# Gated cross-attention, top-2 mixture of experts and feed-forward block on 2048 tokens

A Trainium2 kernel in raw Bass, and a series of changes to it. Each change is traced through the code, then its result is given.

The kernel gives each engine its own instruction stream and orders them with counting semaphores such as `dve_s`, `act_xbT` and `ln_var`. Its first PE loop runs `NG + 3` = 7 skewed iterations over four groups of 512 tokens: it transposes normalised rows, computes scores, attends to the context and computes router logits. Scores use columns 0 to 255 of `bank[2]` and logits the columns from 256; attention results use `bank[4]` and `bank[5]`, and the `xbT` transposes use `bank[6]` and `bank[7]`. Meanwhile ScalarE and Pool split expert weights into `EH` and `EL`, through a ring of four slots in `ES`. Later phases run the expert blocks, then a second sequence of matrix layers with weights split into a rounded and a low part.

## The inputs

The reference program's inputs, by name, type and shape:

~~~text
x: float32 [2, 1024, 256]
ctx_1024: float32 [2, 64, 256]
g_xattn: float32 [2]
g_ffn: float32 [2]
L0_xattn_Wq: float32 [256, 256]
L0_xattn_bq: float32 [256]
L0_xattn_Wk: float32 [256, 256]
L0_xattn_bk: float32 [256]
L0_xattn_Wv: float32 [256, 256]
L0_xattn_bv: float32 [256]
L0_ffn_gate_w: float32 [256, 16]
L0_ffn_w1: float32 [16, 256, 128]
L0_ffn_w3: float32 [16, 256, 128]
L0_ffn_w2: float32 [16, 128, 256]
L1_xattn_W: float32 [256, 512]
L1_xattn_b: float32 [256]
L1_ffn_w1_w: float32 [1024, 256]
L1_ffn_w1_s: float32 [1024]
L1_ffn_w2_w: float32 [1024, 256]
L1_ffn_w2_s: float32 [1024]
L1_ffn_h1_w: float32 [1024, 1024]
L1_ffn_h1_s: float32 [1024]
L1_ffn_h2_w: float32 [1024, 1024]
L1_ffn_h2_s: float32 [1024]
L1_ffn_w3_w: float32 [256, 1024]
L1_ffn_w3_s: float32 [256]
~~~

## The kernel

This version passes the check below. Parts that the changes do not touch are left out, as marked.

~~~python
from contextlib import ExitStack
import concourse.bass as bass
from concourse import mybir
F32 = mybir.dt.float32
F32R = mybir.dt.float32r
I32 = mybir.dt.int32
U32 = mybir.dt.uint32
F16 = mybir.dt.float16
ALU = mybir.AluOpType
ACT = mybir.ActivationFunctionType
AX = mybir.AxisListType
P = 128
D = 256
DK = D // P
T = 2048
NT = T // P
TG = 4
GN = TG * P
NG = NT // TG
NB = 2
KEYS = 64
E = 16
H = 128
TOPK = 2
F = 1024
FK = F // P
PANEL = 512
NPAN = FK + 2 * 2 * FK + DK * FK * P // PANEL
EXP_COLS = DK * 2 * H + D
EPS = 1e-5
NBLK = T * TOPK // P + E
LATE = 16
C_BQ, C_BK, C_S1, C_S2, C_H1, C_H2, C_N = 0, 2, 4, 12, 20, 28, 36
R_BV, R_B1, R_S3, R_G, R_N = 0, 256, 512, 768, 772
K_TRI, K_R = 0, P
K_B = K_R + P
K_E = K_B + NBLK
K_TOK = K_E + E
K_SEG = K_TOK + NT
K_N = K_SEG + E * NT
class Chain:
    def __init__(self, eng, sem):
        self.eng, self.sem, self.n = eng, sem, 0
    def __call__(self, ins):
        self.n += 1
        ins.then_inc(self.sem, 1)
    def done(self):
        self.eng.wait_ge(self.sem, self.n)
    def restart(self):
        self.done()
        self.eng.sem_clear(self.sem)
        self.n = 0
def flamingo_kernel(nc, x, ctxT, cols, rows, wq, wkT, wvT, gate, experts, w1T, w2T, panels, consts, identity, out):
    with ExitStack() as ctx:
        at = [nc.sbuf_base + (-nc.sbuf_base) % 32]
        def place(name, shape, dt=F32, offset=None):
            size = 4
            for n in shape[1:]:
                size *= n
            if offset is None:
                offset = at[0]
                at[0] += size + -size % 32
            return nc.alloc_sbuf_tensor_at(name, shape, dt, offset=offset), offset + size
        def psum(name):
            return ctx.enter_context(nc.psum_tensor(name, [P, 512], F32))
        def sem(name):
            return ctx.enter_context(nc.semaphore(name))
# ... lines 68 to 74 left out
        X, _ = place("X", [P, NT, D])
# ... lines 76 to 94 left out
        LN = 4
# ... lines 96 to 111 left out
        def over(start, end):
            top = [start]
            def put(name, shape, dt=F32):
                size = 2 if dt == F16 else 4
                for n in shape[1:]:
                    size *= n
                offset = top[0]
                top[0] += size + -size % 32
                assert top[0] <= end, (name, top[0], end)
                return nc.alloc_sbuf_tensor_at(name, shape, dt, offset=offset)
            return put
        e_off = w_end - 4 * LATE * PANEL
        put = over(e_off, b_end)
        EH, EL = put("EH", [P, E * EXP_COLS], F32R), put("EL", [P, E * EXP_COLS], F32R)
# ... lines 126 to 137 left out
        QK = put("QK", [P, DK, P])
        qkrow = put("qkrow", [1, NB, TG, KEYS])
        V = put("V", [KEYS, NB, D])
        csum = put("csum", [P, DK * NB])
        xb = put("xb", [P, NG, TG, D])
        NES = 4
        ES = put("ES", [P, NES, EXP_COLS])
        put = over(xt_off, sg_off)
        xaT, xbT = put("xaT", [P, DK, GN]), put("xbT", [P, DK, GN])
        put = over(sg_off, xn_off)
        pr = put("pr", [P, 2, TG, KEYS])
# ... lines 149 to 177 left out
        STAGES = 4
# ... lines 179 to 189 left out
        LG = TG * KEYS
# ... lines 191 to 205 left out
        dve_den, pe_pT, act_pT, pe_o, dve_x1 = (sem(n) for n in ("dve_den", "pe_pT", "act_pT", "pe_o", "dve_x1"))
        pe_xbT, act_xbT, dve_res = sem("pe_xbT"), sem("act_xbT"), sem("dve_res")
        pe_lg, dve_lt, act_lt, dve_both, pe_rank = (sem(n) for n in ("pe_lg", "dve_lt", "act_lt", "dve_both", "pe_rank"))
        dve_oh, pe_perm, dve_perm = sem("dve_oh"), sem("pe_perm"), sem("dve_perm")
# ... lines 210 to 221 left out
        xb_dram = nc.dram_tensor("xb_dram", (T, D), F32, kind="Internal").ap()
        ys_dram = nc.dram_tensor("ys_dram", (NBLK * P, D), F32, kind="Internal").ap()
        KEY_LOADS, OTHER_LOADS = 5, 6
        BODY = 8
# ... lines 226 to 240 left out
        def panel_stage(c):
            c %= STAGES
            return stage[:, c, :] if c < 2 else stage2[:, c - 2, :]
        def panel_place(w):
            if w < NPAN - LATE:
                return Wr[:, w * PANEL:(w + 1) * PANEL]
            return Wlo[:, w % 2, :]
        def hold(eng, i):
            if not isinstance(i, int):
                eng.sem_inc(held, 1)
        def tiles(g):
            return lambda j: X[:, bass.ds(g * TG + j, 1), :].rearrange("p a d -> p (a d)")
        def group(g):
            return X[:, bass.ds(g * TG, TG), :]
        @block.sync
        def _(eng):
            def load_expert(e):
                if e >= NES:
                    eng.wait_ge(pool_el, e - NES + 1)
                eng.dma_start(ES[:, e % NES, :], experts[e]).then_inc(dma_exp[e % NES], 16)
# ... lines 261 to 276 left out
            for g in range(NG):
# ... lines 278 to 280 left out
                eng.dma_start(xb_dram.rearrange("(t p) d -> p t d", p=P)[:, g * TG:(g + 1) * TG, :],
                              xb[:, g, :, :]).then_inc(dma_xb, 16)
            def sp_block(i, c):
                whole = isinstance(i, int)
# ... lines 285 to 294 left out
            def ys_blocks(i):
                return ys_dram.rearrange("(b p) d -> b p d", p=P)[i]
# ... lines 297 to 303 left out
            def store_result(g):
                if g < NG - 1:
                    eng.wait_ge(f_out, g + 1)
                    eng.dma_start(out_tiles[:, g * TG:(g + 1) * TG, :], outb[:, :, :]).then_inc(f_dma, 16)
                    return
                for q in range(2):
                    eng.wait_ge(f_out, g + q + 1)
                    eng.dma_start(out_tiles[:, g * TG + 2 * q:g * TG + 2 * q + 2, :],
                                  outb[:, 2 * q:2 * q + 2, :]).then_inc(f_dma, 16)
# ... lines 313 to 337 left out
            def factors(which, g):
                eng.wait_ge(ln_var[which], g + 1)
                if not (isinstance(g, int) and g == 0):
                    eng.wait_ge(ln_done[which], TG * g)
                eng.tensor_tensor(rstd[:, which, :], veps[:, which, :], mhalf[:, :], ALU.pow).then_inc(ln_rstd[which], 1)
                eng.wait_ge(ln_rstd[which], 2 * g + 1)
                eng.tensor_tensor(nmr[:, which, :], nmean[:, which, :], rstd[:, which, :],
                                  ALU.mult).then_inc(ln_rstd[which], 1)
            done = [0]
            def split_low(n):
                for e in range(done[0], min(E, done[0] + n)):
                    eng.wait_ge(act_eh, e + 1)
                    eng.tensor_tensor(EL[:, e * EXP_COLS:(e + 1) * EXP_COLS], ES[:, e % NES, :],
                                      EH[:, e * EXP_COLS:(e + 1) * EXP_COLS].bitcast(F32),
                                      ALU.subtract).then_inc(pool_el, 1)
                done[0] += n
# ... lines 354 to 379 left out
            def add_row(g):
                eng.wait_ge(ln_done[2], TG * (g + 1))
                b = g // (NG // NB)
                eng.tensor_tensor(group(g), group(g), crow[:, b:b + 1, :].to_broadcast([P, TG, D]),
                                  ALU.add).then_inc(n_row, 1)
# ... lines 385 to 393 left out
            def late_panels(first, last):
                for w in range(first, last):
                    eng.wait_ge(dma_pan[w % 2], 16 * (NPAN // STAGES + w // 2 + 1))
                    eng.tensor_copy(Wr[:, (NPAN - LATE + w) * PANEL:(NPAN - LATE + w + 1) * PANEL],
                                    stage[:, w % 2, :]).then_inc(pool_late, 1)
# ... lines 399 to 405 left out
            def low_panels(g, first, last):
                with eng.Fori(first // 2, last // 2) as j:
                    for b in range(2):
                        eng.wait_ge(dma_pan[b], (g * (NPAN // 2) + j) * 16 + (NPAN // STAGES + LATE // 2 + 1) * 16)
                        eng.wait_ge(lo_used, g * NPAN + 2 * j + (b + 1))
                        eng.tensor_tensor(Wlo[:, b, :], stage[:, b, :],
                                          Wr[:, bass.ds((2 * j + b) * PANEL, PANEL)].bitcast(F32),
                                          ALU.subtract).then_inc(lo_ready, 1)
            def add_residual(g):
                eng.wait_ge(f_w3r, 2 * g + 3)
                eng.tensor_tensor(outb[:, :, :], outb[:, :, :], group(g), ALU.add).then_inc(f_out, 1)
            def front(g):
                gather_rows(g)
                factors(2, g)
                add_row(g)
# ... lines 421 to 442 left out
            def make_next(j):
                if make and j < TG:
                    make(j)
                    made[j] = own.n
# ... lines 447 to 461 left out
        def normalise(eng, src, dst, which, g):
            eng.wait_ge(ln_rstd[which], 2 * g + 2)
            hold(eng, g)
            for j in range(TG):
                ins = eng.activation(dst(j), src(j), ACT.Identity, bias=nmr[:, which, j:j + 1],
                                     scale=rstd[:, which, j:j + 1])
                ins.then_inc(ln_done[which], 1)
        @block.vector
        def _(eng):
            own = Chain(eng, dve_own)
            eng.wait_ge(dma_x, 16)
            statistics(eng, own, tiles(0), 0, 0)
            eng.wait_ge(dma_k, 16 * KEY_LOADS)
            own(eng.reduce_sum(csum[:, :], ctxTs[:, :, :].rearrange("p k (b n) -> p (k b) n", b=NB), AX.X))
# ... lines 476 to 486 left out
            def rest_of_setup():
                eng.wait_ge(dma_w, 16 * OTHER_LOADS)
                eng.wait_ge(pe_setup, 4)
                own(eng.tensor_copy(V[:, :, :], bank[7][0:KEYS, :].rearrange("p (b d) -> p b d", b=NB)))
                eng.wait_ge(act_setup, 3)
                own(eng.tensor_scalar(w3s[:, :], bank[6][:, 0:D], tg[:, 3:4], None, ALU.mult))
                own(eng.tensor_scalar(crow[:, :, :], bank[3][:, :].rearrange("p (b d) -> p b d", b=NB), tg[:, 1:2],
                                      None, ALU.mult))
                own.done()
                eng.memset(diff[:, :], 0.0).then_inc(dve_setup, 1)
                own(eng.tensor_copy(W1h[:, :, :], W1s[:, :, :]))
                own.done()
                own(eng.tensor_tensor(W1l[:, :, :], W1s[:, :, :], W1h[:, :, :].bitcast(F32), ALU.subtract))
            def scores_shifted(g):
                eng.wait_ge(pe_s, g + 1)
                sc = bank[2][:, 0:TG * KEYS].rearrange("p (t n) -> p t n", t=TG)
                own(eng.reduce_max(mx[:, :], sc, AX.X))
                own.done()
                eng.tensor_tensor(pr[:, g % 2, :, :], sc, mx[:, :].unsqueeze(2).to_broadcast([P, TG, KEYS]),
                                  ALU.subtract).then_inc(dve_s, 1)
            def weights_sum(g):
                eng.wait_ge(act_p, g + 1)
                own(eng.reduce_sum(den[:, :], pr[:, g % 2, :, :], AX.X))
                own.done()
                own(eng.reciprocal(den[:, :], den[:, :]))
                own.done()
                own(eng.tensor_scalar(coef[:, :], den[:, :], tg[:, 0:1], None, ALU.mult))
                own.done()
            def attended(g):
                def make(j):
                    eng.wait_ge(pe_o, 2 * g + j // 2 + 1)
                    own(eng.scalar_tensor_tensor(tiles(g)(j), bank[4 + j // 2][:, (j % 2) * D:(j % 2 + 1) * D],
                                                 coef[:, j:j + 1], tiles(g)(j), ALU.mult, ALU.add))
                statistics(eng, own, tiles(g), 1, g, make)
            def residual(g):
                eng.wait_ge(ln_done[1], TG * (g + 1))
                own(eng.scalar_tensor_tensor(group(g), xb[:, g, :, :], tg[:, 2:3], group(g), ALU.mult, ALU.add))
            c_r, c_b = kc[:, K_R:K_R + P], kc[:, K_B:K_B + NBLK]
            c_e, c_tok, c_seg = kc[:, K_E:K_E + E], kc[:, K_TOK:K_TOK + NT], kc[:, K_SEG:K_SEG + E * NT]
            def logits_shifted(g):
                eng.wait_ge(pe_lg, g + 1)
                lg = bank[2][:, LG:LG + TG * E].rearrange("p (t e) -> p t e", t=TG)
                ts = slice(g * TG, (g + 1) * TG)
                own(eng.reduce_max(mxr[:, ts], lg, AX.X))
                own.done()
                eng.tensor_tensor(lt[:, ts, :], lg, mxr[:, ts].unsqueeze(2).to_broadcast([P, TG, E]),
                                  ALU.subtract).then_inc(dve_lt, 1)
# ... lines 534 to 556 left out
            for k in range(NG + 3):
                if 1 <= k <= NG:
                    weights_sum(k - 1)
                if k + 1 < NG:
                    eng.wait_ge(dma_x, 16 * (k + 2))
                    statistics(eng, own, tiles(k + 1), 0, k + 1)
                if k >= 3:
                    logits_shifted(k - 3)
# ... lines 565 to 642 left out
            def low_x(i, b):
                eng.wait_ge(b_xh, i + 1)
                eng.tensor_tensor(bxl[:, b, :, :], bank[b][:, 0:DK * P].rearrange("p (k n) -> p k n", k=DK),
                                  bxh[:, b, :, :].bitcast(F32), ALU.subtract).then_inc(b_xl, 1)
            def product(i, b):
                eng.wait_ge(b_si, i + 1)
                eng.tensor_tensor(bh[:, b, :], bank[2 + b][:, H:2 * H], bsg[:, b, :], ALU.mult).then_inc(b_h, 1)
            def low_h(i, b):
                eng.wait_ge(b_hh, i + 1)
                eng.tensor_tensor(bhl[:, b, :], bank[4 + b][:, 0:P], bhh[:, b, :].bitcast(F32),
                                  ALU.subtract).then_inc(b_hl, 1)
            def check_panel(w, c, rounded):
                eng.wait_ge(act_pan, w + 1)
                eng.scalar_tensor_tensor(panel_stage(c), panel_stage(c), 1.0, rounded.bitcast(F32), ALU.mult,
                                         ALU.not_equal, accum_out=diff[:, bass.ds(w, 1)]).then_inc(dve_pan, 1)
# ... lines 658 to 675 left out
            def x2(g):
                def make(j):
                    eng.wait_ge(dma_yg[j], 16 * TOPK * g + 16 * TOPK)
                    for r, src in enumerate((xn, y2)):
                        if r:
                            own.done()
                        w = wtop[:, bass.ds(g * TG + j, 1), r:r + 1].rearrange("p a b -> p (a b)")
                        own(eng.scalar_tensor_tensor(tiles(g)(j), src[:, j, :], w, tiles(g)(j), ALU.mult, ALU.add))
                statistics(eng, own, tiles(g), 2, g, make)
            def low3(g):
                for k in range(DK):
                    eng.wait_ge(n_h3, DK * g + k + 1)
                    ins = eng.tensor_tensor(xTl[:, k, :], bank[6 + k][:, :], xTh[:, k, :].bitcast(F32), ALU.subtract)
                    if k < DK - 1:
                        own(ins)
                ins.then_inc(n_l3, 1)
            def x3(g):
                def make(j):
                    if j % 2 == 0:
                        eng.wait_ge(n_row, g + 1)
                        eng.wait_ge(n_p1, 2 * g + j // 2 + 1)
                        rows_ = X[:, bass.ds(g * TG + j, 2), :].rearrange("p a d -> p (a d)")
                        own(eng.scalar_tensor_tensor(rows_, bank[6 + j // 2][:, :], tg[:, 1:2], rows_, ALU.mult, ALU.add))
                statistics(eng, own, tiles(g), 3, g, make)
            def low4(g):
                for k in range(DK):
                    eng.wait_ge(n_h4, DK * g + k + 1)
                    ins = eng.tensor_tensor(xTl[:, k, :], bank[6 + k][:, :], xTh[:, k, :].bitcast(F32), ALU.subtract)
                    if k < DK - 1:
                        own(ins)
                ins.then_inc(n_l4, 1)
            def ffn(g, more):
                g3 = 3 * g
                for m in range(FK + 1):
                    if m < FK:
                        eng.wait_ge(f_act[m], g3 + 2)
                        eng.scalar_tensor_tensor(sg[:, m % 3, :], bank[2 * (m % 2) + 1][:, :], colv[:, C_S2 + m:C_S2 + m + 1],
                                                 sg[:, m % 3, :], ALU.mult, ALU.mult).then_inc(f_h[m], 1)
                    if m > 0:
                        eng.wait_ge(f_hh[m - 1], g + 1)
                        eng.tensor_tensor(hA[1][:, m - 1, :], sg[:, (m - 1) % 3, :], hA[0][:, m - 1, :].bitcast(F32),
                                          ALU.subtract).then_inc(f_hl[m - 1], 1)
                for layer, h in ((1, hB), (2, hA)):
                    for m in range(FK):
                        if layer == 1 and m == 0:
                            eng.wait_ge(f_dma, 16 * g + 16)
                        r = (8 * layer + m) % 3
                        eng.wait_ge(f_act[m], g3 + (layer + 2))
                        own(eng.tensor_copy(h[0][:, m, :], sg[:, r, :]))
                        own.done()
                        eng.tensor_tensor(h[1][:, m, :], sg[:, r, :], h[0][:, m, :].bitcast(F32),
                                          ALU.subtract).then_inc(f_hl[m], 1)
                        if more and layer == 1 and m == 1:
                            x2(g + 1)
                        if more and layer == 1 and m == 7:
                            low3(g + 1)
                        if more and layer == 2 and m == 2:
                            x3(g + 1)
                if more:
                    low4(g + 1)
                for q in range(2):
                    eng.wait_ge(f_w3[q], g + 1)
                    ins = eng.tensor_tensor(outb[:, 2 * q:2 * q + 2, :], bank[4 + q][:, :].rearrange("p (t d) -> p t d", t=2),
                                            w3s[:, :].unsqueeze(1).to_broadcast([P, 2, D]), ALU.mult)
                    ins.then_inc(f_w3r, 1)
                    if not more:
                        half = slice(2 * q, 2 * q + 2)
                        eng.wait_ge(f_w3r, 2 * g + q + 2)
                        eng.tensor_tensor(outb[:, half, :], outb[:, half, :], X[:, g * TG + 2 * q:g * TG + 2 * q + 2, :],
                                          ALU.add).then_inc(f_out, 1)
                own.restart()
            x2(0)
            low3(0)
            x3(0)
            low4(0)
            own.restart()
            with eng.Fori(0, NG - 1) as g:
                ffn(g, True)
            ffn(NG - 1, False)
        @block.scalar
        def _(eng):
            own = Chain(eng, act_own)
            def norm(src, dst, which, g):
                normalise(eng, src, dst, which, g)
            done = [0]
            def split_high(n):
                for e in range(done[0], min(E, done[0] + n)):
                    eng.wait_ge(dma_exp[e % NES], 16 * (e // NES + 1))
                    eng.activation(EH[:, e * EXP_COLS:(e + 1) * EXP_COLS], ES[:, e % NES, :],
                                   ACT.Copy).then_inc(act_eh, 1)
                done[0] += n
            norm(tiles(0), lambda j: xa[:, 0, j, :], 0, 0)
            eng.wait_ge(pe_setup, 1)
            for d in range(DK):
                eng.activation(kT[:, d, :], bank[0][:, d * P:(d + 1) * P], ACT.Identity,
                               bias=colv[:, C_BK + d:C_BK + d + 1]).then_inc(act_setup, 1)
            def empty(dst, b, ready, n, done_sem):
                eng.wait_ge(ready, n)
                for k in range(DK):
                    ins = eng.activation(dst[:, k, :], bank[b + k][:, :], ACT.Copy)
                    ins.then_inc(done_sem, 1)
            for k in range(NG + 3):
                if k < NG:
                    empty(xaT, 0, pe_xaT, k + 1, act_xaT)
                if 1 <= k <= NG:
                    eng.wait_ge(pe_pT, k)
                    eng.activation(pT[:, :], bank[3][0:KEYS, :], ACT.Copy).then_inc(act_pT, 1)
                if 2 <= k < NG + 2:
                    norm(tiles(k - 2), lambda j: xb[:, k - 2, j, :], 1, k - 2)
                if k >= 3:
                    rows_ = lt[:, (k - 3) * TG:(k - 2) * TG, :]
                    eng.wait_ge(dve_lt, k - 2)
                    eng.activation(rows_, rows_, ACT.Exp).then_inc(act_lt, 1)
                split_high(1)
                if k + 1 < NG:
                    if k >= 1:
                        eng.wait_ge(pe_xaT, k)
                    norm(tiles(k + 1), lambda j: xa[:, (k + 1) % 2, j, :], 0, k + 1)
                if 2 <= k < NG + 2:
                    empty(xbT, 6, pe_xbT, k - 1, act_xbT)
                if k < NG:
                    eng.wait_ge(dve_s, k + 1)
                    eng.activation(pr[:, k % 2, :, :], pr[:, k % 2, :, :], ACT.Exp).then_inc(act_p, 1)
                if k == 0:
                    eng.wait_ge(pe_setup, 4)
                    eng.activation(tg[:, :], bank[6][:, D:D + 4], ACT.Tanh).then_inc(act_setup, 1)
                split_high({NG: 0, NG + 1: E}.get(k, 2))
            def high_x(i, b):
                eng.wait_ge(b_tx, i + 1)
                eng.activation(bxh[:, b, :, :].rearrange("p k n -> p (k n)"), bank[b][:, 0:DK * P],
                               ACT.Copy).then_inc(b_xh, 1)
            def silu(i, b):
                eng.wait_ge(b_gu, i + 1)
                eng.activation(bsg[:, b, :], bank[2 + b][:, 0:H], ACT.Silu).then_inc(b_si, 1)
            def high_h(i, b):
                eng.wait_ge(b_th, i + 1)
                eng.activation(bhh[:, b, :], bank[4 + b][:, 0:P], ACT.Copy).then_inc(b_hh, 1)
            def rows_out(i, b, c4):
                eng.wait_ge(b_y, i + 1)
                eng.wait_ge(dma_ys[c4 % 4], 16 * (i // 4) + 16 if isinstance(i, int) else 4 * (i - c4) + 16 * (c4 // 4) + 16)
                eng.activation(yb[:, c4 % 4, :], bank[6 + b][:, 0:D], ACT.Copy).then_inc(b_ye, 1)
            def round_panel(w, c):
                eng.wait_ge(dma_pan[c % STAGES], 16 * (w // STAGES) + 16 if isinstance(w, int)
                            else 4 * (w - c) + 16 * (c // STAGES) + 16)
                dst = panel_place(w) if isinstance(w, int) else Wr[:, bass.ds(w * PANEL, PANEL)]
                if isinstance(w, int) and w >= NPAN - LATE + 2:
                    eng.wait_ge(dve_pan, w - 1)
                hold(eng, w)
                eng.activation(dst, panel_stage(c), ACT.Copy).then_inc(act_pan, 1)
            def act_block(i, c):
                whole = isinstance(i, int)
                if not whole or i + 1 < NBLK:
                    high_x(i + 1, (c + 1) % 2)
                if not whole or i in range(NPAN):
                    round_panel(i, c)
                if not whole or 0 <= i < NBLK:
                    silu(i, c % 2)
                if not whole or 1 <= i <= NBLK:
                    high_h(i - 1, (c - 1) % 2)
                if not whole or 2 <= i <= NBLK + 1:
                    rows_out(i - 2, c % 2, c - 2)
            eng.activation(unused[:, :], ones[:, 0:1], ACT.Silu)
            blocks(eng, act_block, NBLK + 1)
            def norm3(g):
                norm(tiles(g), lambda j: xn[:, j, :], 2, g)
            def norm4(g):
                norm(tiles(g), lambda j: xn[:, j, :], 3, g)
            def high(g, ready, done_sem):
                eng.wait_ge(ready, g + 1)
                for k in range(DK):
                    eng.activation(xTh[:, k, :], bank[6 + k][:, :], ACT.Copy).then_inc(done_sem, 1)
            def ffn(g, more):
                g3 = 3 * g
                for m in range(FK + 1):
                    if m < FK:
                        eng.wait_ge(f_pe[m], g3 + 1)
                        if m < 3:
                            eng.wait_ge(f_hl[m + 5], g3 + 1)
                        else:
                            eng.wait_ge(f_hl[m - 3], g3 + 1 + 1)
                        eng.activation(sg[:, m % 3, :], bank[2 * (m % 2)][:, :], ACT.Silu,
                                       scale=colv[:, C_S1 + m:C_S1 + m + 1]).then_inc(f_act[m], 1)
                    if m > 0:
                        eng.wait_ge(f_h[m - 1], g + 1)
                        eng.activation(hA[0][:, m - 1, :], sg[:, (m - 1) % 3, :], ACT.Copy).then_inc(f_hh[m - 1], 1)
                for layer, c in ((1, C_H1), (2, C_H2)):
                    for m in range(FK):
                        eng.wait_ge(f_pe[m], g3 + (layer + 1))
                        if m < 3:
                            eng.wait_ge(f_hl[m + 5], g3 + layer + 1)
                        else:
                            eng.wait_ge(f_hl[m - 3], g3 + (layer + 1) + 1)
                        eng.activation(sg[:, (8 * layer + m) % 3, :], bank[m % 4][:, :], ACT.Gelu,
                                       scale=colv[:, c + m:c + m + 1]).then_inc(f_act[m], 1)
                        if more and layer == 1 and m == 3:
                            norm3(g + 1)
                        if more and layer == 1 and m == 7:
                            high(g + 1, n_T, n_h3)
                        if more and layer == 2 and m == 4:
                            norm4(g + 1)
                if more:
                    high(g + 1, n_T4, n_h4)
            norm3(0)
            high(0, n_T, n_h3)
            norm4(0)
            high(0, n_T4, n_h4)
            with eng.Fori(0, NG - 1) as g:
                ffn(g, True)
            ffn(NG - 1, False)
        @block.tensor
        def _(eng):
            mm = eng.matmul
            def three(dst, lhs, rhs, first, last):
                mm(dst, lhs[0], rhs[1], start=first, stop=False)
                mm(dst, lhs[1], rhs[0], start=False, stop=False)
                return mm(dst, lhs[0], rhs[0], start=False, stop=last)
            eng.wait_ge(dma_k, 16 * KEY_LOADS)
            eng.wait_ge(pool_const, 1)
            for d in range(DK):
                for k in range(DK):
                    ins = mm(bank[0][:, d * P:(d + 1) * P], WkT[:, k, d * P:(d + 1) * P], ctxTs[:, k, :],
                             start=k == 0, stop=k == DK - 1)
            ins.then_inc(pe_setup, 1)
            eng.wait_ge(act_setup, 2)
            for c in range(DK):
                for k in range(DK):
                    mm(bank[4][:, c * P:(c + 1) * P], Wq[:, k, c * P:(c + 1) * P], kT[:, k, :], start=k == 0, stop=k == DK - 1)
            for k in range(DK):
                ins = mm(bank[5][0:1, 0:P], colv[:, C_BQ + k:C_BQ + k + 1], kT[:, k, :], start=k == 0, stop=k == DK - 1)
            ins.then_inc(pe_setup, 1)
            def rest_of_setup():
                eng.wait_ge(dma_w, 16 * OTHER_LOADS)
                for b in range(NB):
                    dst = bank[7][0:KEYS, b * D:(b + 1) * D]
                    mm(dst, ones[:, 0:KEYS], rowv[:, R_BV:R_BV + D], start=True, stop=False)
                    for k in range(DK):
                        mm(dst, ctxTs[:, k, b * KEYS:(b + 1) * KEYS], WvT[:, k, :], start=False, stop=k == DK - 1)
                mm(bank[6][:, 0:D + 4], ones[:, :], rowv[:, R_S3:R_G + 4], start=True, stop=True).then_inc(pe_setup, 1)
                for b in range(NB):
                    dst = bank[3][:, b * D:(b + 1) * D]
                    mm(dst, ones[:, :], rowv[:, R_B1:R_B1 + D], start=True, stop=False)
                    for k in range(DK):
                        ins = mm(dst, cmean[:, k * NB + b, :], W2T[:, k, :], start=False, stop=k == DK - 1)
                ins.then_inc(pe_setup, 1)
            def transposes(src, b, which, g, sem_done):
                for j in range(TG):
                    eng.wait_ge(ln_done[which], TG * g + j + 1)
                    for k in range(DK):
                        ins = eng.transpose(bank[b + k][:, j * P:(j + 1) * P], src[:, j, k * P:(k + 1) * P], ident[:, :])
                ins.then_inc(sem_done, 1)
            def keep_clock(dst, n):
                for _ in range(n):
                    mm(dst[:, 0:P], ident[:, :], ident[:, :], start=True, stop=True)
            def scores(g):
                b = g // (NG // NB)
                eng.wait_ge(dve_s, g)
                if g >= 3:
                    eng.wait_ge(dve_lt, g - 2)
                keep_clock(bank[2], 0)
                eng.wait_ge(act_xaT, 2 * g + 2)
                mm(bank[2][:, 0:TG * KEYS], ones[:, :], qkrow[:, b, :, :].rearrange("p t n -> p (t n)"),
                   start=True, stop=False, skip_group_check=True)
                for j in range(TG):
                    for k in range(DK):
                        ins = mm(bank[2][:, j * KEYS:(j + 1) * KEYS], xaT[:, k, j * P:(j + 1) * P],
                                 QK[:, k, b * KEYS:(b + 1) * KEYS], start=False,
                                 stop=k == DK - 1, skip_group_check=True)
                ins.then_inc(pe_s, 1)
            def attend(g):
                b = g // (NG // NB)
                if g > 0:
                    eng.wait_ge(ln_var[1], g)
                keep_clock(bank[4], 0)
                eng.wait_ge(act_pT, g + 1)
                for j in range(TG):
                    ins = mm(bank[4 + j // 2][:, (j % 2) * D:(j % 2 + 1) * D], pT[:, j * P:(j + 1) * P], V[:, b, :],
                             start=True, stop=True)
                    if j % 2:
                        ins.then_inc(pe_o, 1)
            def logits(g):
                eng.wait_ge(dve_s, min(NG, g + 3))
                if g > 0:
                    eng.wait_ge(dve_lt, g)
                keep_clock(bank[4], 0)
                eng.wait_ge(act_xbT, 2 * g + 2)
                for j in range(TG):
                    for k in range(DK):
                        ins = mm(bank[2][:, LG + j * E:LG + (j + 1) * E], xbT[:, k, j * P:(j + 1) * P], gw[:, k, :],
                                 start=k == 0, stop=k == DK - 1)
                ins.then_inc(pe_lg, 1)
            for k in range(NG + 3):
                if k < NG:
                    transposes(xa[:, k % 2, :, :], 0, 0, k, pe_xaT)
                if k == 0:
                    eng.wait_ge(dve_setup, 2)
                if k == 1:
                    eng.wait_ge(dve_setup, 3)
                if 1 <= k <= NG:
                    eng.wait_ge(act_p, k)
                    for j in range(TG):
                        ins = eng.transpose(bank[3][0:KEYS, j * P:(j + 1) * P], pr[:, (k - 1) % 2, j, :], ident[:, :])
                    ins.then_inc(pe_pT, 1)
                if k >= 3:
                    logits(k - 3)
                if 1 <= k <= NG:
                    attend(k - 1)
                if k < NG:
                    scores(k)
                if k == 0:
                    rest_of_setup()
                if 2 <= k < NG + 2:
                    eng.wait_ge(act_xbT, 2 * (k - 2))
                    keep_clock(bank[6], 0)
                    transposes(xb[:, k - 2, :, :], 6, 1, k - 2, pe_xbT)
            eng.wait_ge(dve_both, NG)
            rhs = both[:, :, :].rearrange("p e t -> p (e t)")
            mm(bank[0][:, 0:E * NT], kc[:, K_TRI:K_TRI + P], rhs, start=True, stop=True)
            mm(bank[1][:, 0:E * NT], ones128[:, :], rhs, start=True, stop=True).then_inc(pe_rank, 1)
            for n in range(TOPK * NT):
                if n % NT == 0:
                    eng.wait_ge(dve_oh, n // NT + 1)
                ins = mm(bank[2][:, 0:NBLK], ohr[:, n, :], ohb[:, n // NT, n % NT, :], start=n == 0, stop=n == TOPK * NT - 1)
            ins.then_inc(pe_perm, 1)
            def load_offsets(i, c):
                _, values = nc.values_load_multi_w_load_instructions(
                    eoff[0:1, bass.ds(i, BODY + 2)], engines=(mybir.EngineType.PE,), min_val=0, max_val=(E - 1) * EXP_COLS,
                    skip_runtime_bounds_check_because="DVE has bounded them")
                offsets.clear()
                offsets.update({c - 2 + n: v for n, v in enumerate(values)})
            def x_columns(i, b, c4):
                eng.wait_ge(dma_xg[c4 % 4], 16 * (i // 4) + 16 if isinstance(i, int) else 4 * (i - c4) + 16 * (c4 // 4) + 16)
                if not isinstance(i, int) or i >= 2:
                    eng.wait_ge(b_xl, i - 1)
                for k in range(DK):
                    ins = eng.transpose(bank[b][:, k * P:(k + 1) * P], xg[:, c4 % 4, k * P:(k + 1) * P], ident[:, :])
                ins.then_inc(b_tx, 1)
            def gate_up(i, b, at_):
                eng.wait_ge(b_xl, i + 1)
                if not isinstance(i, int) or i >= 2:
                    eng.wait_ge(b_h, i - 1)
                for k in range(DK):
                    w = bass.ds(at_ + k * 2 * H, 2 * H)
                    ins = three(bank[2 + b][:, 0:2 * H], (bxh[:, b, k, :], bxl[:, b, k, :]), (EH[:, w], EL[:, w]),
                                k == 0, k == DK - 1)
                ins.then_inc(b_gu, 1)
            def h_columns(i, b):
                eng.wait_ge(b_h, i + 1)
                if not isinstance(i, int) or i >= 2:
                    eng.wait_ge(b_hl, i - 1)
                eng.transpose(bank[4 + b][:, 0:P], bh[:, b, :], ident[:, :]).then_inc(b_th, 1)
            def down(i, b, at_):
                eng.wait_ge(b_hl, i + 1)
                if not isinstance(i, int) or i >= 2:
                    eng.wait_ge(b_ye, i - 1)
                w = bass.ds(at_ + 2 * DK * H, D)
                three(bank[6 + b][:, 0:D], (bhh[:, b, :], bhl[:, b, :]), (EH[:, w], EL[:, w]), True, True).then_inc(b_y, 1)
            def pe_block(i, c):
                whole = isinstance(i, int)
                if not whole or i + 1 < NBLK:
                    x_columns(i + 1, (c + 1) % 2, c + 1)
                if not whole or 0 <= i < NBLK:
                    gate_up(i, c % 2, offsets[c])
                if not whole or 1 <= i <= NBLK:
                    h_columns(i - 1, (c - 1) % 2)
                if not whole or 2 <= i <= NBLK + 1:
                    down(i - 2, c % 2, offsets[c - 2])
            offsets = {}
            eng.wait_ge(dve_perm, 2)
            eng.wait_ge(pool_el, E)
            blocks(eng, pe_block, NBLK + 1, load_offsets)
            def T3(g):
                if not (isinstance(g, int) and g == 0):
                    eng.wait_ge(n_l4, g)
                transposes(xn, 6, 2, g, n_T)
            def part1(g):
                eng.wait_ge(n_l3, g + 1)
                for j in range(TG):
                    dst = bank[6 + j // 2][:, (j % 2) * D:(j % 2 + 1) * D]
                    for k in range(DK):
                        ins = three(dst, (xTh[:, k, j * P:(j + 1) * P], xTl[:, k, j * P:(j + 1) * P]),
                                    (W1h[:, k, :], W1l[:, k, :]), k == 0, k == DK - 1)
                    if j % 2:
                        ins.then_inc(n_p1, 1)
            def T4(g):
                transposes(xn, 6, 3, g, n_T4)
            def ffn(g, more, general):
                g3 = 3 * g
                panel = [0]
                def low_part(count):
                    w = panel[0]
                    panel[0] += 1
                    eng.wait_ge(lo_ready, g * NPAN + (w + 3))
                    return Wlo[:, w % 2, :]
                for m in range(FK):
                    if m >= 2:
                        eng.wait_ge(f_h[m - 2], g + 1)
                    elif m == 0:
                        eng.wait_ge(n_l4, g + 1)
                        eng.wait_ge(f_act[5], g3 + 1)
                    else:
                        eng.wait_ge(f_act[7], g3 + 1)
                    w = Wr[:, m * PANEL:(m + 1) * PANEL].rearrange("p (u k n) -> p u k n", u=2, k=DK)
                    lo = low_part(1).rearrange("p (u k n) -> p u k n", u=2, k=DK) if general else None
                    for u in range(2):
                        dst = bank[2 * (m % 2) + u][:, :]
                        for k in range(DK):
                            mm(dst, w[:, u, k, :], xTh[:, k, :], start=k == 0, stop=False)
                            ins = mm(dst, w[:, u, k, :], xTl[:, k, :], start=False, stop=k == DK - 1 and not general)
                            if general:
                                ins = mm(dst, lo[:, u, k, :], xTh[:, k, :], start=False, stop=k == DK - 1)
                    ins.then_inc(f_pe[m], 1)
                    if general:
                        eng.wait_ge(f_pe[m], g3 + 1)
                        eng.sem_inc(lo_used, 1)
                for layer, h in ((1, hA), (2, hB)):
                    if layer == 2:
                        eng.wait_ge(pool_late, LATE)
                    for m in range(FK):
# ... lines 1094 to 1158 left out
            eng.wait_ge(ln_var[2], 1)
            keep_clock(bank[6], 7)
            T3(0)
            keep_clock(bank[0], 8)
            part1(0)
            keep_clock(bank[0], 20)
            T4(0)
            keep_clock(bank[0], 10)
            eng.wait_ge(act_pan, NPAN)
            eng.wait_ge(pool_flag, 1)
# ... lines 1169 to 1177 left out
def kernel(**inputs):
# ... lines 1179 to 1184 left out
    def vec(a):
        return con(a.reshape(-1, P).T)
    def row(a):
        return a.reshape(1, -1)
# ... lines 1189 to 1191 left out
    def kxm(w):
        return w.T.reshape(w.shape[1] // P, P, w.shape[0] // P, P)
# ... lines 1194 to 1214 left out
    arrays["consts"] = np.concatenate([
        (r[:, None] < r[None, :]) - 1, np.tile(r, (P, 1)), np.tile(np.arange(NBLK) * P, (P, 1)), np.tile(np.arange(E), (P, 1)),
        np.arange(NT)[None, :] * P + r[:, None], np.tile(seg, (P, 1))], 1).astype(np.float32)
# ... lines 1218 to 1220 left out
    args = [nc.dram_tensor(k, a.shape, mb.dt.from_np(a.dtype), kind="ExternalInput").ap() for k, a in arrays.items()]
    out = nc.dram_tensor("out", (T, D), F32, kind="ExternalOutput").ap()
# ... lines 1223 to 1226 left out
~~~

## The check

Each version is built for the chip and then run in the instruction-level simulator with its race detector on. The run must end, and the outputs must be finite and agree with the reference within bounds. A version can fail by a data race (a PSUM bank conflict among them), a semaphore race, a deadlock, NaN or inf, wrong values, a read of memory that it has not written, or a refusal by the build. The simulator fills memory that was never written with NaN and refuses most reads of bytes that still belong to an earlier tile.

## Change 1, to the kernel above

~~~diff
--- before.py
+++ after.py
@@ -931,7 +931,7 @@
                 eng.wait_ge(dve_s, g)
                 if g >= 3:
                     eng.wait_ge(dve_lt, g - 2)
-                keep_clock(bank[2], 0)
+                keep_clock(bank[2], 4)
                 eng.wait_ge(act_xaT, 2 * g + 2)
                 mm(bank[2][:, 0:TG * KEYS], ones[:, :], qkrow[:, b, :, :].rearrange("p t n -> p (t n)"),
                    start=True, stop=False, skip_group_check=True)
@@ -945,7 +945,7 @@
                 b = g // (NG // NB)
                 if g > 0:
                     eng.wait_ge(ln_var[1], g)
-                keep_clock(bank[4], 0)
+                keep_clock(bank[4], 4)
                 eng.wait_ge(act_pT, g + 1)
                 for j in range(TG):
                     ins = mm(bank[4 + j // 2][:, (j % 2) * D:(j % 2 + 1) * D], pT[:, j * P:(j + 1) * P], V[:, b, :],
@@ -956,7 +956,7 @@
                 eng.wait_ge(dve_s, min(NG, g + 3))
                 if g > 0:
                     eng.wait_ge(dve_lt, g)
-                keep_clock(bank[4], 0)
+                keep_clock(bank[2], 4)
                 eng.wait_ge(act_xbT, 2 * g + 2)
                 for j in range(TG):
                     for k in range(DK):
@@ -985,7 +985,7 @@
                     rest_of_setup()
                 if 2 <= k < NG + 2:
                     eng.wait_ge(act_xbT, 2 * (k - 2))
-                    keep_clock(bank[6], 0)
+                    keep_clock(bank[6], 4)
                     transposes(xb[:, k - 2, :, :], 6, 1, k - 2, pe_xbT)
             eng.wait_ge(dve_both, NG)
             rhs = both[:, :, :].rearrange("p e t -> p (e t)")
~~~

The change turns the four empty `keep_clock` calls in the first PE loop into four dummy matmuls each and moves the one in `logits` from `bank[4]` to `bank[2]`. Two things are to be checked: whether the waits on `dve_s` and `dve_lt` free all of `bank[2]` before the dummies in `logits` and `scores`, and whether every setup read of `bank[6]` precedes its first dummies.

`scores_shifted(g)` reads the scores with `reduce_max` and, behind `own.done()`, with the `tensor_tensor` that raises `dve_s`; `logits_shifted` ends likewise on `dve_lt`. `logits(g)` runs at `k = g + 3`, with scores issued up to group min(3, g + 2), and waits for `min(NG, g + 3)` on `dve_s` and `g` on `dve_lt`. `scores(g)` waits for `g` on `dve_s`; only `scores(3)` follows a `logits` call, and it waits for `dve_lt` 1. Neither set of dummies meets a DVE read of `bank[2]`, the collision of which the Trainium skill's PSUM page warns, and the next matmul has `start=True`.

PE's `rest_of_setup` fills 260 columns of `bank[6]`. `Tanh` reads the last four and raises `act_setup` to 3. DVE awaits that, reads the other 256 into `w3s`, passes `own.done()` and then issues the `memset` on `dve_setup`.

PE awaits two `dve_setup` counts at `k == 0` without this one, since DVE first needs `pe_setup` 4, and the third at `k == 1`. The first `bank[6]` dummies come at `k = 2`, after every setup read. From `k = 3` on, `act_xbT` at `2 * (k - 2)` counts both ScalarE copies of each earlier group. The `bank[4]` dummies follow `scores(0)`, which multiplies by the `QK` made from the setup product there, and for later groups `ln_var[1]` at `g`, the variance of rows that `attended(g - 1)` has updated from that bank.

Verdict: it passes the check.

Result: the version passed the check.

## Change 2, on top of change 1

~~~diff
--- before.py
+++ after.py
@@ -780,19 +780,16 @@
                 if 1 <= k <= NG:
                     eng.wait_ge(pe_pT, k)
                     eng.activation(pT[:, :], bank[3][0:KEYS, :], ACT.Copy).then_inc(act_pT, 1)
-                if 2 <= k < NG + 2:
-                    norm(tiles(k - 2), lambda j: xb[:, k - 2, j, :], 1, k - 2)
                 if k >= 3:
                     rows_ = lt[:, (k - 3) * TG:(k - 2) * TG, :]
                     eng.wait_ge(dve_lt, k - 2)
                     eng.activation(rows_, rows_, ACT.Exp).then_inc(act_lt, 1)
-                split_high(1)
+                if 2 <= k < NG + 2:
+                    norm(tiles(k - 2), lambda j: xb[:, k - 2, j, :], 1, k - 2)
                 if k + 1 < NG:
                     if k >= 1:
                         eng.wait_ge(pe_xaT, k)
                     norm(tiles(k + 1), lambda j: xa[:, (k + 1) % 2, j, :], 0, k + 1)
-                if 2 <= k < NG + 2:
-                    empty(xbT, 6, pe_xbT, k - 1, act_xbT)
                 if k < NG:
                     eng.wait_ge(dve_s, k + 1)
                     eng.activation(pr[:, k % 2, :, :], pr[:, k % 2, :, :], ACT.Exp).then_inc(act_p, 1)
@@ -931,7 +928,7 @@
                 eng.wait_ge(dve_s, g)
                 if g >= 3:
                     eng.wait_ge(dve_lt, g - 2)
-                keep_clock(bank[2], 4)
+                keep_clock(bank[2], 6)
                 eng.wait_ge(act_xaT, 2 * g + 2)
                 mm(bank[2][:, 0:TG * KEYS], ones[:, :], qkrow[:, b, :, :].rearrange("p t n -> p (t n)"),
                    start=True, stop=False, skip_group_check=True)
@@ -945,7 +942,7 @@
                 b = g // (NG // NB)
                 if g > 0:
                     eng.wait_ge(ln_var[1], g)
-                keep_clock(bank[4], 4)
+                keep_clock(bank[4], 8)
                 eng.wait_ge(act_pT, g + 1)
                 for j in range(TG):
                     ins = mm(bank[4 + j // 2][:, (j % 2) * D:(j % 2 + 1) * D], pT[:, j * P:(j + 1) * P], V[:, b, :],
@@ -956,7 +953,7 @@
                 eng.wait_ge(dve_s, min(NG, g + 3))
                 if g > 0:
                     eng.wait_ge(dve_lt, g)
-                keep_clock(bank[2], 4)
+                keep_clock(bank[2], 2)
                 eng.wait_ge(act_xbT, 2 * g + 2)
                 for j in range(TG):
                     for k in range(DK):
@@ -985,7 +982,7 @@
                     rest_of_setup()
                 if 2 <= k < NG + 2:
                     eng.wait_ge(act_xbT, 2 * (k - 2))
-                    keep_clock(bank[6], 4)
+                    keep_clock(bank[6], 6)
                     transposes(xb[:, k - 2, :, :], 6, 1, k - 2, pe_xbT)
             eng.wait_ge(dve_both, NG)
             rhs = both[:, :, :].rearrange("p e t -> p (e t)")
~~~

The change reorders the ScalarE loop, drops its `split_high(1)` and `empty(xbT, ...)` lines, and alters four `keep_clock` counts. Two things are to be checked: whether the remaining `split_high` calls fill all of `EH` in step with the `ES` ring, and whether `xbT` is filled and `act_xbT` reaches the counts that `logits` and the `bank[6]` transposes wait for.

At `k = 0` ScalarE runs one `split_high(2)`, so `act_eh` stands at 2. Pool's third `split_low` turn waits for `act_eh` 3, and `load_expert(6)` on SP for `pool_el` 3. The third increment belongs to the `split_high` that closes `k = 1`. Ahead of it stands `norm(tiles(k + 1), ...)`, which waits for `ln_rstd[0]` at 2 * 2 + 2 = 6, raised by Pool's `factors(0, 2)`.

Both Pool calls share one queue, strict FIFO by the Trainium skill's PSUM page. With the `split_low` turn in front the circle closes here: ScalarE waits for `factors(0, 2)`, Pool for `act_eh` 3, and that increment lies behind ScalarE's own wait. `act_p` stays at 1, so `weights_sum(1)` on DVE stops too, and PE stops in the `transposes` call that opens `k = 2`, which waits for `ln_done[0]` at 9.

The second fault lies later, at `k = 3`, and catches the other order. With `empty(xbT, ...)` deleted, `act_xbT` stays 0 while `logits(0)` waits for 2, so `pe_lg` and `dve_lt` never reach 1. In either order of Pool's calls the kernel cannot end.

Verdict: it deadlocks.

Result: the version deadlocked.

~~~text
DeadlockException: Deadlock detected!
simulate(): machine quiescent with 56 timeline(s) still parked — deadlock:
  core 0 I-1777: parked on SemWait { wait: SyncWait { sync_type: semaphore, id: 155, ant_name: Some("act_p"), wait_mode: sem_ge_imm, wait_value: Some(2), wait_reg: None }, receive_overhead_ns: 7 }
  core 0 I-1779: parked on DeviceAcquire { device: Engine { engine: DVE, component: WAIT_STAGE }, role: OTHER, parts: DeviceParts { mask: 65535, mode: 0 } }
  core 0 I-1781: parked on DeviceAcquire { device: Engine { engine: DVE, component: WAIT_STAGE }, role: OTHER, parts: DeviceParts { mask: 65535, mode: 0 } }
  core 0 I-1783: parked on DeviceAcquire { device: Engine { engine: DVE, component: WAIT_STAGE }, role: OTHER, parts: DeviceParts { mask: 65535, mode: 0 } }
[cut]
~~~

## Change 3, on top of change 1

This one passes the check and is taken as given; later changes start from it.

~~~diff
--- before.py
+++ after.py
@@ -931,7 +931,7 @@
                 eng.wait_ge(dve_s, g)
                 if g >= 3:
                     eng.wait_ge(dve_lt, g - 2)
-                keep_clock(bank[2], 4)
+                keep_clock(bank[2], 6)
                 eng.wait_ge(act_xaT, 2 * g + 2)
                 mm(bank[2][:, 0:TG * KEYS], ones[:, :], qkrow[:, b, :, :].rearrange("p t n -> p (t n)"),
                    start=True, stop=False, skip_group_check=True)
@@ -956,7 +956,7 @@
                 eng.wait_ge(dve_s, min(NG, g + 3))
                 if g > 0:
                     eng.wait_ge(dve_lt, g)
-                keep_clock(bank[2], 4)
+                keep_clock(bank[2], 6)
                 eng.wait_ge(act_xbT, 2 * g + 2)
                 for j in range(TG):
                     for k in range(DK):
~~~

## Change 4, on top of change 3

~~~diff
--- before.py
+++ after.py
@@ -945,7 +945,7 @@
                 b = g // (NG // NB)
                 if g > 0:
                     eng.wait_ge(ln_var[1], g)
-                keep_clock(bank[4], 4)
+                keep_clock(bank[4], 8)
                 eng.wait_ge(act_pT, g + 1)
                 for j in range(TG):
                     ins = mm(bank[4 + j // 2][:, (j % 2) * D:(j % 2 + 1) * D], pT[:, j * P:(j + 1) * P], V[:, b, :],
@@ -956,7 +956,7 @@
                 eng.wait_ge(dve_s, min(NG, g + 3))
                 if g > 0:
                     eng.wait_ge(dve_lt, g)
-                keep_clock(bank[2], 6)
+                keep_clock(bank[2], 2)
                 eng.wait_ge(act_xbT, 2 * g + 2)
                 for j in range(TG):
                     for k in range(DK):
@@ -985,7 +985,7 @@
                     rest_of_setup()
                 if 2 <= k < NG + 2:
                     eng.wait_ge(act_xbT, 2 * (k - 2))
-                    keep_clock(bank[6], 4)
+                    keep_clock(bank[6], 6)
                     transposes(xb[:, k - 2, :, :], 6, 1, k - 2, pe_xbT)
             eng.wait_ge(dve_both, NG)
             rhs = both[:, :, :].rearrange("p e t -> p (e t)")
~~~

The change issues eight dummy matmuls in `attend`, two in `logits` and six before the `xbT` transposes, where there were four, six and four. Two things are to be checked: whether DVE has finished with the previous contents of `bank[4]` before `attend` issues its dummies, and whether the `act_xbT` wait, placed ahead of the `ln_done[1]` waits, alone protects `bank[6]` from its dummies in later iterations.

`attend(0)` runs at `k = 1`, after the wait for `dve_setup` 3 and after `scores(0)`, which stands behind `dve_setup` 2 and whose operand `QK` was made from the setup product in `bank[4]`. For `g > 0` the old contents are the results of group `g - 1`. `attended(g - 1)` reads them through `make`, which rewrites the rows handed to `statistics`, and `factors` takes `ln_var[which]` at `g + 1` as the sign that the variance of group `g` is ready. `ln_var[1]` at `g` is therefore the variance of rows that already hold all of `bank[4]`, and the eight dummies follow `eng.wait_ge(ln_var[1], g)`.

The `ln_done[1]` waits sit inside `transposes` and guard the source `xb`. The later readers of `bank[6]` are ScalarE's copies in `empty`, each with its own increment, which by the Trainium skill's PSUM page fires on completion. Two copies per group give 2, 4 and 6, the values that `2 * (k - 2)` takes at `k` = 3, 4 and 5. Each wait thus covers every group transposed so far, and the six dummies need nothing from `ln_done[1]`.

Verdict: it passes the check.

Result: the version passed the check.
